# A change to a kernel

A Trainium2 kernel in raw Bass. Each change is traced through the code before it is run; then its result is given, and at the end why.

## The inputs

From the reference program:

~~~python
kernel_name = 'mk_seq_postln_d1_jaxref_r8_83fcb6'
~~~

The reference program's inputs, by name, type and shape:

~~~text
L0_attn_X: float32 [1, 2048, 256]
L0_attn_Wq: float32 [256, 256]
L0_attn_bq: float32 [256]
L0_attn_Wk: float32 [256, 256]
L0_attn_bk: float32 [256]
L0_attn_Wv: float32 [256, 256]
L0_attn_bv: float32 [256]
L0_attn_Wo: float32 [256, 256]
L0_attn_bo: float32 [256]
L0_ffn_w_gate: int8 [256, 1024]
L0_ffn_w_up: int8 [256, 1024]
L0_ffn_w_down: int8 [1024, 256]
L0_ffn_s_gate: float32 [1024]
L0_ffn_s_up: float32 [1024]
L0_ffn_s_down: float32 [256]
~~~

## The kernel

This version passes the check below. Parts that the changes do not touch are left out, as marked.

~~~python
import math
import numpy as np
import concourse.bass as bass
from concourse import mybir
from contextlib import ExitStack
def layer_program(nc, X, Wq, bq, Wk, bk, Wv, bv, Wo, bo, w_gate, w_up, w_down, s_gate, s_up, s_down, out):
    f32, f32r, bf16 = mybir.dt.float32, mybir.dt.float32r, mybir.dt.bfloat16
    i8, i32 = mybir.dt.int8, mybir.dt.int32
    ALU = mybir.AluOpType
    ACT = mybir.ActivationFunctionType
    AXX = mybir.AxisListType.X
    MAX_ACROSS = bass.bass_isa.ReduceOp.max
    P = 128
    S, HID = X.shape[1], X.shape[2]
    NH = 16
    HD = HID // NH
    INTER = s_gate.shape[0]
    KO = HID // P
    TT = S // P
    CW = 512
    CH = S // CW
    TPC = TT // CH
    MT = INTER // P
    HPB = P // HD
    NQ = 4
    QUADS = NH // NQ
    STEPS = CH * QUADS
    UPS = TT
    UW = CW // HD
    SHIFT_ROWS = 2
    PROD = 1 + SHIFT_ROWS
    ROWS = PROD + 3 * HD
    HALF = 64
    VW = HD + 1
    NSLOT = 2
    HALVES = 6
    RESULTS = 6
    SCALE = float(HD) ** -0.5
    SAFE = 40.0
    EPS = 1e-5
    POLY = dict(a=-1.7910860616458801, b=29.463461117307876, c=366.63643517373805, e=3.375058155969141,
                scale=0.0009381183410730146, d=-0.9116985966799364)
    TO_BITS = SCALE * math.log2(math.e) * 2 ** 23
    LOWEST = -126.0 * 2 ** 23
    FRACTION, ONE, EXPONENT, BIAS = 0x007FFFFF, 0x3F800000, 0x7F800000, 0x40000000
    with ExitStack() as ctx:
        KB = 1024
        arena_at = (nc.sbuf_base + 63) // 64 * 64
        place_at = [arena_at]
        def place(name, shape, dt, at=None):
            size = int(np.prod(shape[1:])) * {f32: 4, f32r: 4, i32: 4, bf16: 2, i8: 1}[dt]
            where = place_at[0] if at is None else at
            if at is None:
                place_at[0] += (size + 63) // 64 * 64
            return nc.alloc_sbuf_tensor_at(name, shape, dt, offset=where)
        def region(size):
            at = place_at[0]
            place_at[0] += size
            return at
        x_tok = place("x_tok", [P, TT, HID], f32)
        at = place_at[0]
# ... lines 62 to 82 left out
        exact_flag = place("exact_flag", [P, 1], i32)
        row_max = place("row_max", [P, STEPS, NQ * TPC], f32)
        shift = place("shift", [HALF, SHIFT_ROWS, CW], f32r)
        shift_rest = place("shift_rest", [HALF, CW], f32)
# ... lines 87 to 129 left out
        at_dram = nc.dram_tensor("at_dram", [CH, HD, NH, VW, UW], f32).ap()
        ps = ctx.enter_context(nc.psum_tensor("ps", [P, 8, CW], f32))
        ACC = 6
        def sem(name):
            return ctx.enter_context(nc.semaphore(name))
# ... lines 135 to 163 left out
        norms_reduced = sem("norms_reduced")
        flag_ready = sem("flag_ready")
        gen_loaded = sem("gen_loaded")
        gen_tile = sem("gen_tile")
        gen_scores = sem("gen_scores")
        gen_max = sem("gen_max")
        gen_turned = sem("gen_turned")
        gen_split = sem("gen_split")
        gen_reloaded = sem("gen_reloaded")
        bound_ready = sem("bound_ready")
        bound_zero = sem("bound_zero")
        k_loaded = [sem(f"k_loaded{i}") for i in range(QUADS)]
        q_loaded = [sem(f"q_loaded{i}") for i in range(NSLOT)]
        scores_ready = sem("scores_ready")
        exp_done = sem("exp_done")
        poly_read = sem("poly_read")
        poly_bits = sem("poly_bits")
        poly_exponent = sem("poly_exponent")
        poly_square = sem("poly_square")
        poly_line = sem("poly_line")
        poly_cube = sem("poly_cube")
        poly_done = sem("poly_done")
        pv_done = sem("pv_done")
        attn_saved = sem("attn_saved")
        at_put = [sem(f"at_put{i}") for i in range(2)]
        at_moved = sem("at_moved")
        den_ready = sem("den_ready")
        attn_scaled = sem("attn_scaled")
        ffn_w_ready = sem("ffn_w_ready")
        bo_added = sem("bo_added")
        wo_psum = sem("wo_psum")
        ln1_sum = sem("ln1_sum")
        ln1_stat = sem("ln1_stat")
        ln1_var = sem("ln1_var")
        ln1_rstd = sem("ln1_rstd")
        ln1_mean = sem("ln1_mean")
        ln1_ready = sem("ln1_ready")
        yt_psum = sem("yt_psum")
        yt_hi_ready = sem("yt_hi_ready")
        yt_ready = sem("yt_ready")
        gate_up_psum = sem("gate_up_psum")
        gate_up_free = sem("gate_up_free")
        silu_done = sem("silu_done")
        h_hi_ready = sem("h_hi_ready")
        h_ready = sem("h_ready")
        down_psum = sem("down_psum")
        down_free = sem("down_free")
        ln2_sum = sem("ln2_sum")
        ln2_stat = sem("ln2_stat")
        ln2_gate = sem("ln2_gate")
        ln2_aggr = sem("ln2_aggr")
        ln2_var = sem("ln2_var")
        ln2_rstd = sem("ln2_rstd")
        ln2_ready = sem("ln2_ready")
        tail_scaled = sem("tail_scaled")
        tail_sum = sem("tail_sum")
        tail_stat = sem("tail_stat")
        tail_aggr = sem("tail_aggr")
        tail_var = sem("tail_var")
        tail_rstd = sem("tail_rstd")
        tail_mean = sem("tail_mean")
        tail_normed = sem("tail_normed")
        tail_ready = sem("tail_ready")
        stored = sem("stored")
        block = ctx.enter_context(nc.Block())
        x_view = X.rearrange("a (j d c u) n -> (a j) d u c n", d=CH, c=CH, u=UW)
        out_view = out.rearrange("a (j d c u) n -> (a c) d u j n", d=CH, c=CH, u=UW)
        FFN_BANK = 7
        LAST = CH - 1
        EVEN = 2
        def out_bank(c, b):
            return FFN_BANK if c < LAST else 1 + 2 * b
        def turn_bank(c, ko):
            return FFN_BANK if c < LAST - 1 else 2 * ko
        QK = [(c, k) for c in range(CH) for k in (0, 2, 1, 3)]
        NQK = len(QK)
        QK_BANKS = 4
        X_BANK = 6
        WARM_BANK, WARM_BEFORE, WARM_BEHIND = 5, 24, 8
        V_BANK = [4, 5, 2, 3, 4, 7, 6, 7]
        V_LATE = 6
        NORM_BANK = [6, 7, 0, 1]
        LAST_SQUARES = NQK - 4
        QUERY = 16 * 2 * NQ
        SHIFT = 16 * NQ
        def loaded(s):
            return QUERY + (s // 2) * (QUERY + SHIFT)
        def keys_of(quad):
            return 16 * 2 * NQ * 2 if quad == 0 else 16 * (2 * NQ + 2)
        def poly_tiles(s):
            return [] if s == 0 else [10, 13] if s == 1 else [2, 6, 10, 13]
        def value_order(s):
            behind = {2: 5, 6: 9, 10: 12, 13: 15}
            late = {behind[kt]: kt for kt in poly_tiles(s)}
            others = [kt for kt in range(UPS) if kt not in poly_tiles(s)]
            return [late[i] if i in late else others.pop(0) for i in range(UPS)]
        def slot_of(g):
            return (0, 2, 4, 1, 3, 5)[g % HALVES]
        ORDER = [value_order(s) for s in range(STEPS)]
        BY_POLY = [2 * (UPS * s + kt) for s in range(STEPS) for kt in poly_tiles(s)]
        POLY_NO = {g: n for n, g in enumerate(BY_POLY)}
        def poly_products(g):
            s, kt = g // 2 // UPS, g // 2 % UPS
            return UPS * s + ORDER[s].index(kt) + 1
        def products_of(g):
            return g // 2 + 1
        def part_of(c, k, part):
            if k < 2:
                return qy[:, c, k, part, :]
            return k_part[k - 2][:, part, c * CW:(c + 1) * CW]
        @block.sync
        def _(sp):
            def load_weight(i, w):
                sp.dma_start(w_raw[:, i, :].rearrange("p (k n) -> p k n", k=KO),
                             w.rearrange("(k p) n -> p k n", p=P)).then_inc(w_loaded[i], 16)
            def load_x(j):
                for d in range(CH):
                    sp.dma_start(x_tok[UW * d:UW * (d + 1), TPC * j:TPC * (j + 1), :], x_view[j, d]
                                 ).then_inc(x_loaded[j], 16)
            for d in range(2):
                sp.dma_start(x_tok[UW * d:UW * (d + 1), 0:TPC, :], x_view[0, d]).then_inc(x_loaded[0], 16)
            load_weight(1, Wk)
            load_x(1)
            load_weight(2, Wv)
            load_x(2)
            load_x(3)
            sp.dma_start(bv_b[:], bv.partition_broadcast(P)).then_inc(bv_loaded, 16)
            sp.dma_start(bo_b[:], bo.partition_broadcast(P)).then_inc(bo_loaded, 16)
            sp.dma_start(wo[:], Wo.rearrange("(k p) n -> p k n", p=P)).then_inc(w_loaded[3], 16)
            sp.dma_start(sdown_b[:], s_down.partition_broadcast(P)).then_inc(scales_loaded, 16)
            sp.dma_start(sgate_c[:], s_gate.rearrange("(k p) -> p k", p=P),
                         allow_slow_non_contiguous=True).then_inc(scales_loaded, 16)
            sp.dma_start(sup_c[:], s_up.rearrange("(k p) -> p k", p=P),
                         allow_slow_non_contiguous=True).then_inc(scales_loaded, 16)
            sp.dma_start(down8[:], w_down.rearrange("(k p) n -> p k n", p=P)).then_inc(late_loaded, 16)
            def load_q(s, slot, hh, done):
                h, base, c = NQ * (s % QUADS) + hh, HALF * (hh % 2) + PROD, s // QUADS
                row, ko = HD * (h % HPB), h // HPB
                dst, src = q_slot[slot].bitcast(f32), qy.bitcast(f32)
                sp.dma_start(dst[base:base + 2 * HD, hh // 2, :],
                             src[row:row + HD, c, ko, 0:1, :].to_broadcast([HD, 2, CW])
                             ).then_inc(done, 16)
                sp.dma_start(dst[base + 2 * HD:base + 3 * HD, hh // 2, :],
                             src[row:row + HD, c, ko, 1, :]).then_inc(done, 16)
            def load_k(quad, hh, first=0, last=S):
                h, base = NQ * quad + hh, HALF * (hh % 2) + PROD
                row, ko = HD * (h % HPB), h // HPB
                dst, src = k_stack[quad].bitcast(f32), k_part[ko].bitcast(f32)
                sp.dma_start(dst[base:base + 2 * HD, hh // 2, first:last],
                             src[row:row + HD, 0:2, first:last]).then_inc(k_loaded[quad], 16)
                sp.dma_start(dst[base + 2 * HD:base + 3 * HD, hh // 2, first:last],
                             src[row:row + HD, 0, first:last]).then_inc(k_loaded[quad], 16)
            def load_keys(quad):
                ones = k_stack[0].bitcast(f32)
                for half in range(2):
                    at = HALF * half
                    sp.dma_start(k_stack[quad].bitcast(f32)[at:at + PROD, :, :], ones[at:at + PROD, :, :]
                                 ).then_inc(k_loaded[quad], 16)
                for hh in range(NQ):
                    load_k(quad, hh)
            def load_queries(s, slot, done):
                for hh in range(NQ):
                    load_q(s, slot, hh, done)
            def load_shift(s, slot, done):
                for hh in range(NQ):
                    at, row = HALF * (hh % 2) + 1, NQ * s + hh
                    sp.dma_start(q_slot[slot].bitcast(f32)[at:at + SHIFT_ROWS, hh // 2, :],
                                 shift.bitcast(f32)[row:row + 1, :, :]).then_inc(done, 16)
            def move_out(s):
                c = s // QUADS
                for hh in range(NQ):
                    sp.dma_start(at_dram[c, :, NQ * (s % QUADS) + hh, :, :].rearrange("r d u -> d r u"),
                                 attn_q[s % 2][32 * hh:32 * hh + VW, :, :]).then_inc(at_put[s % 2], 16)
            def move_in(c):
                for i in range(2):
                    sp.wait_ge(at_put[i], 16 * NQ * (QUADS // 2) * (c + 1))
                if c:
                    sp.wait_ge(wo_psum, 2 * c)
                for ko in range(KO):
                    sp.dma_start(at32[:, ko, :, :], at_dram[c, HPB * ko:HPB * (ko + 1), :, :, :]
                                 .rearrange("r h d u -> (r h) d u")).then_inc(at_moved, 16)
            sp.wait_ge(lo_ready, 1)
            load_queries(0, 0, q_loaded[0])
# ... lines 347 to 359 left out
            for quad in range(2):
                sp.wait_ge(k_loaded[quad], keys_of(quad))
            load_keys(3)
            sp.wait_ge(flag_ready, 1)
            need_exact = sp.value_load(exact_flag[0:1, 0:1], min_val=0, max_val=1)
            with sp.If(need_exact > 0):
                sp.wait_ge(q_loaded[0], QUERY)
                for s in range(STEPS):
                    if s:
                        sp.wait_ge(gen_max, s * NQ * TPC + 2)
                    load_queries(s, 0, gen_loaded)
                sp.wait_ge(gen_max, STEPS * NQ * TPC + 2)
                load_queries(0, 0, gen_reloaded)
                sp.wait_ge(gen_split, 3)
                load_shift(0, 0, gen_reloaded)
                load_shift(1, 1, gen_reloaded)
                sp.wait_ge(gen_reloaded, QUERY + 2 * SHIFT)
            sp.wait_ge(v_psum, TT // 2)
            sp.dma_start(gate8[:], w_gate.rearrange("(k p) n -> p k n", p=P)).then_inc(late_loaded, 16)
            sp.dma_start(up8[:], w_up.rearrange("(k p) n -> p k n", p=P)).then_inc(late_loaded, 16)
            for s in range(STEPS):
                if s + NSLOT < STEPS:
                    sp.wait_ge(scores_ready, 2 * UPS * (s + 1))
                    load_queries(s + NSLOT, s % NSLOT, q_loaded[s % NSLOT])
                    load_shift(s + NSLOT, s % NSLOT, q_loaded[s % NSLOT])
                sp.wait_ge(attn_saved, s + 1)
                move_out(s)
                if s % QUADS == QUADS - 1:
                    move_in(s // QUADS)
            for c in range(LAST):
                sp.wait_ge(ln2_ready, 2 * c + 2)
                for d in range(CH):
                    sp.dma_start(out_view[c, d], out_tmp[UW * d:UW * (d + 1), :, :]).then_inc(stored, 16)
            for i in range(TPC):
                if i < TPC - 1:
                    sp.wait_ge(tail_normed, i + 1)
                else:
                    sp.wait_ge(tail_ready, 1)
                for d in range(CH if i < TPC - 1 else 2):
                    sp.dma_start(out_view[LAST, d, :, i, :], out_tmp[UW * d:UW * (d + 1), i, :]).then_inc(stored, 16)
            sp.wait_ge(stored, 16 * CH * (LAST + TPC))
        @block.gpsimd
        def _(pool):
            steps = [0]
            def then(instruction):
                steps[0] += 1
                instruction.then_inc(pool_step, 1)
                pool.wait_ge(pool_step, steps[0])
            then(nc.gpsimd.memset(ident[:], 0.0))
            nc.gpsimd.affine_select(out=ident[:], in_=ident[:], compare_op=ALU.not_equal, fill=1.0, base=0,
                                    pattern=[[-1, P]], channel_multiplier=1).then_inc(consts_ready, 1)
            then(nc.gpsimd.memset(head_sum[:], 1.0))
            then(nc.gpsimd.affine_select(out=head_sum[:], in_=head_sum[:], compare_op=ALU.is_ge, fill=0.0, base=0,
                                         pattern=[[-HD, 32]], channel_multiplier=1))
            nc.gpsimd.affine_select(out=head_sum[:], in_=head_sum[:], compare_op=ALU.is_ge, fill=0.0, base=HD - 1,
                                    pattern=[[HD, 32]], channel_multiplier=-1).then_inc(consts_ready, 1)
            nc.gpsimd.memset(minus_half[:], -0.5).then_inc(warm_ready, 1)
            pool.wait_ge(warm_ready, 1)
            for half in range(2):
                nc.gpsimd.memset(k_stack[0].bitcast(f32)[HALF * half:HALF * half + PROD, :, :], 1.0
                                 ).then_inc(ones_ready, 1)
                pool.wait_ge(ones_ready, half + 1)
            pool.wait_ge(w_ready, 3)
            nc.gpsimd.memset(v_all[:, :, :, HD:VW], 1.0).then_inc(v_ones, 1)
            for n in range(LAST_SQUARES):
                c, k = QK[n]
                part = part_of(c, k, 0).bitcast(f32)
                pool.wait_ge(hi_ready, n + 1)
                nc.gpsimd.tensor_tensor(squares[:, k, c * CW:(c + 1) * CW], part, part, ALU.mult
                                        ).then_inc(squares_pool, 1)
            pool.wait_ge(norms_ready, 3)
            nc.gpsimd.partition_all_reduce(norm_all[:], norm_qk[:], P, MAX_ACROSS).then_inc(norms_reduced, 1)
            pool.wait_ge(bo_loaded, 16)
            pool.wait_ge(xt_ready, 2 * CH)
            for t in range(0, TT, 2):
                nc.gpsimd.tensor_tensor(x_tok[:, t:t + 2, :], x_tok[:, t:t + 2, :],
                                        bo_b[:].unsqueeze(1).to_broadcast([P, 2, HID]), ALU.add
                                        ).then_inc(bo_added, 1)
            def ln1_power(c):
                pool.wait_ge(ln1_var, c + 1)
                nc.gpsimd.tensor_tensor(rstd[:, TPC * c:TPC * (c + 1)], var_eps[:], minus_half[:], ALU.pow
                                        ).then_inc(ln1_rstd, 1)
            pool.wait_ge(late_loaded, 16 * 3)
            for c in range(LAST - 1):
                ln1_power(c)
            pool.wait_ge(scores_ready, 2 * UPS * (STEPS - QUADS + 1))
            nc.gpsimd.tensor_copy(wg[:], gate8[:].bitcast(i8)).then_inc(ffn_w_ready, 1)
            nc.gpsimd.tensor_copy(wu[:], up8[:].bitcast(i8)).then_inc(ffn_w_ready, 1)
            ln1_power(LAST - 1)
            pool.wait_ge(poly_done, len(BY_POLY))
            nc.gpsimd.tensor_copy(wd[:], down8[:].bitcast(i8)).then_inc(ffn_w_ready, 1)
            for c in range(LAST):
                pool.wait_ge(down_free, 2 * c + 2)
                nc.gpsimd.tensor_tensor(r_tmp[:], r_tmp[:], x_by[:, :, c, :], ALU.add).then_inc(ln2_sum, 1)
                pool.wait_ge(ln2_var, c + 1)
                nc.gpsimd.tensor_tensor(rstd[:, 0:TPC], var_eps[:], minus_half[:], ALU.pow).then_inc(ln2_rstd, 1)
                if c == 0:
                    ln1_power(LAST)
            for i in range(TPC):
                pool.wait_ge(tail_var, i + 1)
                nc.gpsimd.tensor_tensor(rstd[:, i:i + 1], var_eps[:, i:i + 1], minus_half[:, 0:1], ALU.pow
                                        ).then_inc(tail_rstd, 1)
        @block.scalar
        def _(act):
            act.dma_start(w_raw[:, 0, :].rearrange("p (k n) -> p k n", k=KO),
                          Wq.rearrange("(k p) n -> p k n", p=P)).then_inc(w_loaded[0], 16)
            for d in range(2, CH):
                act.dma_start(x_tok[UW * d:UW * (d + 1), 0:TPC, :], x_view[0, d]).then_inc(x_loaded[0], 16)
            act.dma_start(bq_c[:], bq.rearrange("(k p) -> p k", p=P),
                          allow_slow_non_contiguous=True).then_inc(bias_loaded, 16)
            act.dma_start(bk_c[:], bk.rearrange("(k p) -> p k", p=P),
                          allow_slow_non_contiguous=True).then_inc(bias_loaded, 16)
            act.wait_ge(warm_ready, 1)
            nc.scalar.activation(warm[:], minus_half[:], ACT.Exp).then_inc(warm_ready, 1)
            def hi_of_w(i):
                act.wait_ge(w_loaded[i], 16)
                nc.scalar.copy(w_hi[:, i, :, :] if i < 2 else wv_hi[:], w_raw[:, i, :].rearrange("p (k n) -> p k n", k=KO)
                               ).then_inc(w_hi_ready, 1)
            def hi_of_x(c):
                for ko in range(KO):
                    t = KO * c + ko
                    act.wait_ge(xt_psum, t + 1)
                    nc.scalar.copy(xt_hi[:, ko, c * CW:(c + 1) * CW], ps[:, X_BANK + ko, :]
                                   ).then_inc(xt_hi_ready, 1)
            hi_of_w(0)
            hi_of_x(0)
            hi_of_w(1)
            hi_of_w(2)
            for n, (c, k) in enumerate(QK):
                b_c = bq_c if k < 2 else bk_c
                if n == 0:
                    act.wait_ge(bias_loaded, 16 * 2)
                act.wait_ge(proj_psum, n + 1)
                nc.scalar.activation(part_of(c, k, 0), ps[:, n % QK_BANKS, :], ACT.Identity,
                                     bias=b_c[:, k % 2:k % 2 + 1]).then_inc(hi_ready, 1)
                if n >= LAST_SQUARES:
                    act.wait_ge(hi_ready, n + 1)
                    nc.scalar.activation(squares[:, k, c * CW:(c + 1) * CW], part_of(c, k, 0).bitcast(f32), ACT.Square
                                         ).then_inc(squares_act, 1)
                if n % 4 == 1 and c + 1 < CH:
                    hi_of_x(c + 1)
            act.wait_ge(v_psum, V_LATE)
            waited = 0
            for g in range(2 * UPS * STEPS):
                ring, first = g % 3, int(g in POLY_NO)
                act.wait_ge(scores_ready, g + 1)
                if g == 3:
                    act.wait_ge(v_psum, TT // 2)
                if g >= HALVES and products_of(g - HALVES) > waited:
                    waited = products_of(g - HALVES)
                    act.wait_ge(pv_done, waited)
                nc.scalar.activation(
                    probs[:, slot_of(g), first:2, :].rearrange("p a b -> p (a b)"),
                    ps[:, 2 * ring + first:2 * ring + 2, :].rearrange("p a b -> p (a b)"),
                    ACT.Exp, bias=0.0, scale=SCALE).then_inc(exp_done, 1)
            act.wait_ge(warm_ready, 2)
            nc.scalar.activation(warm[:], minus_half[:], ACT.Silu)
            act.wait_ge(scales_loaded, 16 * 3)
            def h_high(u):
                act.wait_ge(gate_up_free, u + 1)
                nc.scalar.copy(h_hi[:, u % MT, :], h32[:, u % 2, :]).then_inc(h_hi_ready, 1)
            for u in range(CH * MT):
                act.wait_ge(gate_up_psum, u + 1)
                if u >= 2:
                    act.wait_ge(gate_up_free, u - 1)
                nc.scalar.activation(sg[:, u % 2, :], ps[:, u % 2, :], ACT.Silu, scale=sgate_c[:, u % MT:u % MT + 1]
                                     ).then_inc(silu_done, 1)
                if u % MT:
                    h_high(u - 1)
                if u % MT == MT - 1:
                    h_high(u)
            act.wait_ge(stored, 16 * CH * LAST)
            for i in range(TPC - 1):
                act.wait_ge(tail_mean, i + 1)
                nc.scalar.activation(out_tmp[:, i, :], r_tmp[:, i, :], ACT.Identity, scale=rstd[:, i:i + 1],
                                     bias=neg_mean[:, i:i + 1]).then_inc(tail_normed, 1)
            act.wait_ge(tail_ready, 1)
            for d in range(2, CH):
                act.dma_start(out_view[LAST, d, :, TPC - 1, :], out_tmp[UW * d:UW * (d + 1), TPC - 1, :]
                              ).then_inc(stored, 16)
        @block.vector
        def _(dve):
            steps = [0]
            def then(instruction):
                steps[0] += 1
                instruction.then_inc(dve_step, 1)
                dve.wait_ge(dve_step, steps[0])
# ... lines 547 to 551 left out
            def lo_of_w(i):
                dve.wait_ge(w_hi_ready, i + 1)
                hi, lo = (w_hi[:, i, :, :], w_lo[:, i, :, :]) if i < 2 else (wv_hi[:], wv_lo[:])
                nc.vector.tensor_tensor(lo, w_raw[:, i, :].rearrange("p (k n) -> p k n", k=KO), hi.bitcast(f32),
                                        ALU.subtract).then_inc(w_ready, 1)
            def lo_of_x(c):
                for ko in range(KO):
                    dve.wait_ge(xt_hi_ready, KO * c + ko + 1)
                    nc.vector.tensor_tensor(xt_lo[:, ko, c * CW:(c + 1) * CW], ps[:, X_BANK + ko, :],
                                            xt_hi[:, ko, c * CW:(c + 1) * CW].bitcast(f32), ALU.subtract
                                            ).then_inc(xt_ready, 1)
# ... lines 563 to 566 left out
            for n, (c, k) in enumerate(QK):
                b_c = bq_c if k < 2 else bk_c
                dve.wait_ge(hi_ready, n + 1)
                nc.vector.scalar_tensor_tensor(part_of(c, k, 1), ps[:, n % QK_BANKS, :], b_c[:, k % 2:k % 2 + 1],
# ... lines 571 to 580 left out
            def save_v(p):
                dve.wait_ge(v_psum, p + 1)
                nc.vector.tensor_tensor(
                    v_all[:, 2 * p:2 * p + 2, :, 0:HD],
                    ps[:, V_BANK[p], :].rearrange("p (t h d) -> p t h d", t=2, d=HD),
                    bv_b[:].rearrange("p (h d) -> p h d", d=HD).unsqueeze(1).to_broadcast([P, 2, NH, HD]),
                    ALU.add).then_inc(v_ready, 1)
# ... lines 588 to 595 left out
            def write_bound(slot):
                for half in range(2):
                    row = q_slot[slot][HALF * half:HALF * half + 1, :, :]
                    nc.vector.tensor_scalar(row, row.bitcast(f32), bound_neg[HALF * half:HALF * half + 1, 0:1], None,
                                            ALU.add).then_inc(bound_ready, 1)
# ... lines 601 to 608 left out
            with dve.If(need_exact > 0):
# ... lines 610 to 614 left out
                dve.sem_inc(gen_max, 2)
                with dve.Fori(0, STEPS) as s:
                    dve.wait_ge(gen_loaded, (s + 1) * QUERY)
                    for i in range(NQ * TPC):
# ... lines 619 to 638 left out
            def save_attn(s):
                dve.wait_ge(pv_done, UPS * (s + 1))
                if s >= 2:
                    dve.wait_ge(at_put[s % 2], 16 * NQ * (s // 2))
                nc.vector.tensor_copy(attn_q[s % 2][:], ps[:, ACC, :].rearrange("p (u r) -> p r u", r=HD)
                                      ).then_inc(attn_saved, 1)
            def scale_attn(c):
                dve.wait_ge(at_moved, 16 * KO * (c + 1))
                nc.vector.reciprocal(den[:], at32[:, :, HD, :]).then_inc(den_ready, 1)
                dve.wait_ge(den_ready, c + 1)
                nc.vector.tensor_tensor(at32[:, :, 0:HD, :], at32[:, :, 0:HD, :],
                                        den[:].unsqueeze(2).to_broadcast([P, KO, HD, UW]), ALU.mult
                                        ).then_inc(attn_scaled, 1)
            def ln1_add(c, b):
                bank = out_bank(c, b)
                dve.wait_ge(wo_psum, 2 * c + b + 1)
                nc.vector.tensor_tensor(x_by[:, 2 * b:2 * b + 2, c, :], x_by[:, 2 * b:2 * b + 2, c, :],
                                        ps[:, bank, :].rearrange("p (a b) -> p a b", a=2), ALU.add
                                        ).then_inc(ln1_sum, 1)
            def ln1_stats(c):
                for j in range(TPC):
                    dve.wait_ge(ln1_sum, 2 * c + j // 2 + 1)
                    last = nc.vector.bn_stats(stats[:, TPC * c + j, :], x_by[:, j, c, :])
                last.then_inc(ln1_stat, 1)
            def ln1_variance(c):
                dve.wait_ge(ln1_stat, c + 1)
                for t in range(TPC * c, TPC * (c + 1)):
                    last = nc.vector.bn_aggr(mean_var[:, t, :], stats[:, t, :])
                then(last)
                if c:
                    dve.wait_ge(ln1_rstd, c)
                nc.vector.tensor_scalar(var_eps[:], mean_var[:, TPC * c:TPC * (c + 1), 1], EPS, None, ALU.add
                                        ).then_inc(ln1_var, 1)
            def ln1_scale(c):
                dve.wait_ge(ln1_rstd, c + 1)
                for j in range(TPC):
                    t = TPC * c + j
                    nc.vector.tensor_scalar(x_by[:, j, c, :], x_by[:, j, c, :], mean_var[:, t, 0:1], rstd[:, t:t + 1],
                                            ALU.subtract, ALU.mult).then_inc(ln1_ready, 1)
            def ln1_parts(c, ko):
                bank = turn_bank(c, ko)
                dve.wait_ge(yt_psum, KO * c + ko + 1)
                nc.vector.tensor_copy(qy[:, c, ko, 0, :], ps[:, bank, :]).then_inc(yt_hi_ready, 1)
                dve.wait_ge(yt_hi_ready, KO * c + ko + 1)
                nc.vector.tensor_tensor(qy[:, c, ko, 1, :], ps[:, bank, :], qy[:, c, ko, 0, :].bitcast(f32), ALU.subtract
                                        ).then_inc(yt_ready, 1)
            def exponentials(n):
                g = BY_POLY[n]
                ring, res = g % 3, poly[:, n % RESULTS, :]
                mant_f, bits_f = mant.bitcast(f32), bits.bitcast(f32)
                if n == 0:
                    for quad in range(2, QUADS):
                        dve.wait_ge(k_loaded[quad], keys_of(quad))
                if n:
                    dve.wait_ge(poly_done, n)
                dve.wait_ge(scores_ready, g + 1)
                nc.vector.tensor_scalar(bits[:], ps[:, 2 * ring, :], TO_BITS, LOWEST, ALU.mult, ALU.max
                                        ).then_inc(poly_read, 1)
                dve.wait_ge(poly_read, n + 1)
                nc.vector.tensor_scalar(mant[:], bits[:], FRACTION, ONE, ALU.bitwise_and, ALU.bitwise_or
                                        ).then_inc(poly_bits, 1)
                dve.wait_ge(poly_bits, n + 1)
                nc.vector.tensor_scalar(bits[:], bits[:], EXPONENT, BIAS, ALU.bitwise_and, ALU.bitwise_xor
                                        ).then_inc(poly_exponent, 1)
                if n >= RESULTS:
                    dve.wait_ge(pv_done, poly_products(BY_POLY[n - RESULTS]))
                nc.vector.scalar_tensor_tensor(res, mant_f[:], POLY["a"], mant_f[:], ALU.add, ALU.mult
                                               ).then_inc(poly_square, 1)
                dve.wait_ge(poly_square, 2 * n + 1)
                nc.vector.tensor_scalar(mant_f[:], mant_f[:], POLY["e"], POLY["scale"], ALU.add, ALU.mult
                                        ).then_inc(poly_line, 1)
                nc.vector.scalar_tensor_tensor(res, res, POLY["b"], res, ALU.add, ALU.mult
                                               ).then_inc(poly_square, 1)
                dve.wait_ge(poly_square, 2 * n + 2)
                dve.wait_ge(poly_line, n + 1)
                nc.vector.scalar_tensor_tensor(res, res, POLY["c"], mant_f[:], ALU.add, ALU.mult
                                               ).then_inc(poly_cube, 1)
                dve.wait_ge(poly_exponent, n + 1)
                dve.wait_ge(poly_cube, n + 1)
                nc.vector.scalar_tensor_tensor(res, res, POLY["d"], bits_f[:], ALU.add, ALU.mult
                                               ).then_inc(poly_done, 1)
            dve.wait_ge(bo_added, TT // 2)
            for s in range(STEPS):
                c = s // QUADS - 1
                if s:
                    save_attn(s - 1)
                tiles = [POLY_NO[2 * (UPS * s + kt)] for kt in poly_tiles(s)]
                stage = s % QUADS
                if s < 2:
                    for n in tiles:
                        exponentials(n)
                    continue
                exponentials(tiles[0])
                if c >= 0 and stage == 1:
                    scale_attn(c)
                if c >= 0 and stage == 2:
                    ln1_add(c, 0)
                if c >= 0 and stage == 3:
                    ln1_add(c, 1)
                if c >= 1 and stage == 0:
                    ln1_parts(c - 1, 0)
                exponentials(tiles[1])
                if c >= 0 and stage == 3:
                    ln1_stats(c)
                if c >= 1 and stage == 0:
                    ln1_parts(c - 1, 1)
                exponentials(tiles[2])
                if c >= 0 and stage == 3:
                    ln1_variance(c)
                exponentials(tiles[3])
                if c >= 0 and stage == 3:
                    ln1_scale(c)
            save_attn(STEPS - 1)
            dve.wait_ge(scales_loaded, 16 * 3)
            def scale_down(c):
                for b in range(2):
                    dve.wait_ge(down_psum, c * TPC + 2 * b + 2)
                    nc.vector.tensor_tensor(r_tmp[:, 2 * b:2 * b + 2, :], ps[:, 4 + 2 * b:6 + 2 * b, 0:HID],
                                            sdown_b[:].unsqueeze(1).to_broadcast([P, 2, HID]), ALU.mult
                                            ).then_inc(down_free, 1)
            def ln2_stats(c, b):
                dve.wait_ge(ln2_sum, c + 1)
                for i in range(2 * b, 2 * b + 2):
                    last = nc.vector.bn_stats(stats[:, i, :], r_tmp[:, i, :])
                last.then_inc(ln2_stat, 1)
            def ln2_variance(c):
                dve.wait_ge(ln2_stat, 2 * c + 2)
                for i in range(TPC):
                    last = nc.vector.bn_aggr(mean_var[:, i, :], stats[:, i, :])
                last.then_inc(ln2_aggr, 1)
                dve.wait_ge(ln2_aggr, c + 1)
                nc.vector.tensor_scalar(var_eps[:], mean_var[:, 0:TPC, 1], EPS, None, ALU.add).then_inc(ln2_var, 1)
            def ln2_scale(c, b):
                dve.wait_ge(ln2_rstd, c + 1)
                if c and b == 0:
                    dve.wait_ge(stored, 16 * CH * c)
                for i in range(2 * b, 2 * b + 2):
                    last = nc.vector.tensor_scalar(out_tmp[:, i, :], r_tmp[:, i, :], mean_var[:, i, 0:1],
                                                   rstd[:, i:i + 1], ALU.subtract, ALU.mult)
                last.then_inc(ln2_ready, 1)
            def h_low(u):
                dve.wait_ge(h_hi_ready, u + 1)
                nc.vector.tensor_tensor(h_lo[:, u % MT, :], h32[:, u % 2, :], h_hi[:, u % MT, :].bitcast(f32),
                                        ALU.subtract).then_inc(h_ready, 1)
            for c in range(CH):
                for m in range(MT):
                    u = c * MT + m
                    if c and m == 0:
                        scale_down(c - 1)
                    if c == 1 and m == 0:
                        ln1_add(LAST, 0)
                        ln1_add(LAST, 1)
                    dve.wait_ge(silu_done, u + 1)
                    if u >= 2:
                        dve.wait_ge(h_ready, u - 1)
                    nc.vector.scalar_tensor_tensor(h32[:, u % 2, :], ps[:, 2 + u % 2, :], sup_c[:, m:m + 1],
                                                   sg[:, u % 2, :], ALU.mult, ALU.mult).then_inc(gate_up_free, 1)
                    if m:
                        h_low(u - 1)
                    if m == MT - 1:
                        h_low(u)
                    if c and m in (2, 3):
                        ln2_stats(c - 1, m - 2)
                    if c and m == 4:
                        ln2_variance(c - 1)
                    if c and m in (5, 6):
                        ln2_scale(c - 1, m - 5)
                if c == 0:
                    ln1_parts(LAST - 1, 0)
                    ln1_parts(LAST - 1, 1)
                    scale_attn(LAST)
                if c == 1:
                    ln1_stats(LAST)
                    ln1_variance(LAST)
                    ln1_scale(LAST)
                if c == 2:
                    ln1_parts(LAST, 0)
                    ln1_parts(LAST, 1)
            def tail_stats(i):
                dve.wait_ge(down_psum, LAST * TPC + i + 1)
                nc.vector.tensor_tensor(r_tmp[:, i, :], ps[:, 4 + i, 0:HID], sdown_b[:], ALU.mult
                                        ).then_inc(tail_scaled, 1)
                dve.wait_ge(tail_scaled, i + 1)
                nc.vector.tensor_tensor(r_tmp[:, i, :], r_tmp[:, i, :], x_by[:, i, LAST, :], ALU.add
                                        ).then_inc(tail_sum, 1)
                dve.wait_ge(tail_sum, i + 1)
                nc.vector.bn_stats(stats[:, i, :], r_tmp[:, i, :]).then_inc(tail_stat, 1)
                dve.wait_ge(tail_stat, i + 1)
                nc.vector.bn_aggr(mean_var[:, i, :], stats[:, i, :]).then_inc(tail_aggr, 1)
                dve.wait_ge(tail_aggr, i + 1)
                nc.vector.tensor_scalar(var_eps[:, i:i + 1], mean_var[:, i, 1:2], EPS, None, ALU.add
                                        ).then_inc(tail_var, 1)
            def tail_mean_of(i):
                dve.wait_ge(tail_rstd, i + 1)
                nc.vector.scalar_tensor_tensor(neg_mean[:, i:i + 1], mean_var[:, i, 0:1], -1.0, rstd[:, i:i + 1],
                                               ALU.mult, ALU.mult).then_inc(tail_mean, 1)
            tail_stats(0)
            for i in range(1, TPC):
                tail_stats(i)
                tail_mean_of(i - 1)
# ... lines 839 to 844 left out
        def _(pe):
            def keep_busy(count):
                for _ in range(count):
                    nc.tensor.transpose(ps[:, WARM_BANK, 0:P], ident[:], ident[:])
# ... lines 849 to 851 left out
            def turn_x(j):
                pe.wait_ge(x_loaded[j], 16 * CH)
                if j:
                    pe.wait_ge(xt_ready, KO * j)
                for ko in range(KO):
                    turned = ps[:, X_BANK + ko, :].rearrange("p (d c u) -> p c d u", c=CH, u=UW)
                    for c in range(CH):
                        last = nc.tensor.transpose(turned[:, c, :, :], x_by[:, j, c, ko * P:(ko + 1) * P], ident[:])
                    last.then_inc(xt_psum, 1)
            turn_x(0)
            keep_busy(WARM_BEHIND)
            def products(dst, hi_w, lo_w, hi_x, lo_x, first=False):
                terms = [(w, x, ko) for w, x in ((hi_w, hi_x), (hi_w, lo_x), (lo_w, hi_x)) for ko in range(KO)]
                for n, (w, x, ko) in enumerate(terms):
                    if first and n == KO:
                        pe.wait_ge(xt_ready, KO)
                        pe.wait_ge(w_ready, 1)
                    last = nc.tensor.matmul(dst, w(ko), x(ko), start=(n == 0), stop=(n == len(terms) - 1))
                return last
            for n, (c, k) in enumerate(QK):
                if n == 0:
                    pe.wait_ge(xt_hi_ready, KO)
                    pe.wait_ge(w_hi_ready, 1)
                else:
                    pe.wait_ge(xt_ready, KO * (c + 1))
                    pe.wait_ge(w_ready, 2)
# ... lines 878 to 886 left out
            def norms(n):
                k = QK[NQK - 4 + n][1]
                pe.wait_ge(squares_act, n + 1)
                pe.wait_ge(squares_pool, LAST_SQUARES - 3 + n)
                if n >= 2:
                    pe.wait_ge(lo_ready, NQK - 5 + n)
                for c in range(CH):
                    last = nc.tensor.matmul(ps[32 * c:32 * c + 32, NORM_BANK[n], :], head_sum[:],
                                            squares[:, k, c * CW:(c + 1) * CW], start=True, stop=True)
                if n % 2:
                    last.then_inc(norms_psum, 1)
# ... lines 898 to 923 left out
            with pe.If(need_exact > 0):
# ... lines 925 to 931 left out
                with pe.Fori(0, CH) as c:
                    for quad in range(QUADS):
                        with pe.Fori(0, TPC) as t:
                            pe.wait_ge(gen_tile, ((c * QUADS + quad) * TPC + t) * 2 + 2)
                            for hh in range(NQ):
# ... lines 937 to 943 left out
                                last.then_inc(gen_scores, 1)
                pe.wait_ge(gen_max, STEPS * NQ * TPC + 2)
                for t in range(TPC):
                    nc.tensor.transpose(ps[0:HALF, 0, t * P:(t + 1) * P],
# ... lines 948 to 951 left out
            def scores(g):
                u, p = g // 2, g % 2
                s, kt, ring = u // UPS, u % UPS, g % 3
                slot = s % NSLOT
                if kt == 0 and p == 0:
# ... lines 957 to 965 left out
                elif g < 3:
                    pe.wait_ge(v_ready, 3 + g)
                else:
                    pe.wait_ge(exp_done, g - 2)
                    if g - 3 in POLY_NO:
# ... lines 971 to 977 left out
            def prob_times_v(u):
                s, kt = u // UPS, u % UPS
                if u == 0:
                    pe.wait_ge(v_ones, 1)
# ... lines 982 to 984 left out
                elif kt == 0:
                    pe.wait_ge(attn_saved, s)
                tiles = [ORDER[s][kt], kt, kt, kt]
                pairs = [2 * (UPS * s + tiles[hh]) + hh // 2 for hh in range(NQ)]
                pe.wait_ge(exp_done, 1 + max(pairs[i] for i in range(NQ) if i or pairs[0] not in POLY_NO))
                if pairs[0] in POLY_NO:
                    pe.wait_ge(poly_done, POLY_NO[pairs[0]] + 1)
                for hh in range(NQ):
                    g = pairs[hh]
                    if hh == 0 and g in POLY_NO:
                        prob = poly[:, POLY_NO[g] % RESULTS, :]
                    else:
                        prob = probs[:, slot_of(g), hh % 2, :]
                    last = nc.tensor.matmul(ps[32 * hh:32 * hh + VW, ACC, :],
                                            v_all[:, tiles[hh], NQ * (s % QUADS) + hh, :],
                                            prob, start=(kt == 0), stop=(kt == TT - 1))
                last.then_inc(pv_done, 1)
            def project_out(c, j):
                if j == 0:
# ... lines 1004 to 1019 left out
            def turn_y(c, ko):
                bank = turn_bank(c, ko)
                if ko == 0 and c >= LAST - 1:
                    pe.wait_ge(gate_up_free, MT - 1 if c < LAST else 3 * MT - 1)
                if ko == 0:
                    pe.wait_ge(ln1_ready, TPC * (c + 1))
                elif c < LAST - 1:
                    pe.wait_ge(yt_ready, KO * c + 1)
                for j in range(TPC):
                    last = nc.tensor.transpose(ps[:, bank, j * P:(j + 1) * P], x_by[:, j, c, ko * P:(ko + 1) * P],
                                               ident[:])
                last.then_inc(yt_psum, 1)
            UNITS = UPS * STEPS
            for u in range(UNITS):
# ... lines 1034 to 1039 left out
                if u >= 2:
                    prob_times_v(u - 2)
                s, kt = u // UPS, u % UPS
                c, stage = s // QUADS - 1, s % QUADS
                if c >= 0 and stage in (1, 2) and kt in (8, 15):
# ... lines 1045 to 1050 left out
            def down(u):
                c, m = u // MT, u % MT
                pe.wait_ge(h_ready, u + 1)
                if u == 0:
                    pe.wait_ge(ffn_w_ready, 3)
                    pe.wait_ge(attn_saved, STEPS)
                if m == 0 and c:
                    pe.wait_ge(down_free, 2 * c)
                for i in range(TPC):
                    last = down_tile(m, i)
                    if m == MT - 1:
                        last.then_inc(down_psum, 1)
            def down_tile(m, i):
                for j, h in enumerate((h_hi, h_lo)):
                    last = nc.tensor.matmul(ps[:, 4 + i, 0:HID], h[:, m, i * P:(i + 1) * P], wd[:, m, :],
                                            start=(m == 0 and j == 0), stop=(m == MT - 1 and j == 1))
                return last
            for u in range(CH * MT):
                c, m = u // MT, u % MT
# ... lines 1070 to 1074 left out
                if m == 0 and c:
                    pe.wait_ge(yt_ready, KO * (CH if c == LAST else LAST))
                if m == 0 and c < LAST:
                    pe.wait_ge(yt_ready, KO * (c + 1))
# ... lines 1079 to 1086 left out
                if m == MT - 1 and c in (0, LAST - 1):
                    turn_y(LAST if c else LAST - 1, 0)
                    turn_y(LAST if c else LAST - 1, 1)
                if m == MT - 1 and c < LAST:
                    for b in range(c * MT, (c + 1) * MT):
# ... lines 1092 to 1103 left out
_INS = ['L0_attn_X', 'L0_attn_Wq', 'L0_attn_bq', 'L0_attn_Wk', 'L0_attn_bk', 'L0_attn_Wv', 'L0_attn_bv', 'L0_attn_Wo',
        'L0_attn_bo', 'L0_ffn_w_gate', 'L0_ffn_w_up', 'L0_ffn_w_down', 'L0_ffn_s_gate', 'L0_ffn_s_up', 'L0_ffn_s_down']
def kernel(**inputs):
# ... lines 1107 to 1110 left out
    for name in _INS:
# ... lines 1112 to 1115 left out
        args.append(nc.dram_tensor(f"in_{name}", a.shape, mybir.dt.from_np(a.dtype), kind="ExternalInput").ap())
    shape = np.shape(inputs['L0_attn_X'])
    args.append(nc.dram_tensor("out_0", shape, mybir.dt.float32, kind="ExternalOutput").ap())
    layer_program(nc, *args)
    r = _run(nc, [arrays], core_ids=[0])
    return r.results[0]["out_0"]
~~~

## The check

Each version is built for the chip and then run in the instruction-level simulator with its race detector on. The run must end, and the outputs must be finite and agree with the reference within bounds. A version can fail by a data race, a semaphore race, a deadlock, NaN or inf, wrong values, a read of memory that it has not written, or a refusal by the build. The simulator fills memory that was never written with NaN and refuses most reads of bytes that still belong to an earlier tile.

## Change 1, to the kernel above

~~~diff
--- before.py
+++ after.py
@@ -251,9 +251,9 @@
         def keys_of(quad):
             return 16 * 2 * NQ * 2 if quad == 0 else 16 * (2 * NQ + 2)
         def poly_tiles(s):
-            return [] if s == 0 else [10, 13] if s == 1 else [2, 6, 10, 13]
+            return [] if s == 0 else [10, 13] if s == 1 else [2, 5, 8, 11, 14] if s in (2, 3, 4) else [2, 6, 10, 13]
         def value_order(s):
-            behind = {2: 5, 6: 9, 10: 12, 13: 15}
+            behind = ({2: 4, 5: 7, 8: 10, 11: 13, 14: 15} if len(poly_tiles(s)) == 5 else {2: 5, 6: 9, 10: 12, 13: 15})
             late = {behind[kt]: kt for kt in poly_tiles(s)}
             others = [kt for kt in range(UPS) if kt not in poly_tiles(s)]
             return [late[i] if i in late else others.pop(0) for i in range(UPS)]
@@ -447,6 +447,7 @@
             nc.gpsimd.tensor_copy(wu[:], up8[:].bitcast(i8)).then_inc(ffn_w_ready, 1)
             ln1_power(LAST - 1)
             pool.wait_ge(poly_done, len(BY_POLY))
+            pool.wait_ge(pv_done, UPS * STEPS)
             nc.gpsimd.tensor_copy(wd[:], down8[:].bitcast(i8)).then_inc(ffn_w_ready, 1)
             for c in range(LAST):
                 pool.wait_ge(down_free, 2 * c + 2)
@@ -745,7 +746,8 @@
                 exponentials(tiles[2])
                 if c >= 0 and stage == 3:
                     ln1_variance(c)
-                exponentials(tiles[3])
+                for n in tiles[3:]:
+                    exponentials(n)
                 if c >= 0 and stage == 3:
                     ln1_scale(c)
             save_attn(STEPS - 1)
~~~

### Trace

1. The diff, hunk by hunk.
- `poly_tiles`: steps 2, 3 and 4 get `[2, 5, 8, 11, 14]`. This feeds `BY_POLY`, `POLY_NO`, ring `poly`, the half-writes of `probs`, and the semaphores `poly_*`.
- `value_order`: a second `behind` map for five tiles, changing `ORDER` and so the reads by `prob_times_v`.
- Pool: an added wait on `pv_done` at `UPS * STEPS` before the copy to `wd`.
- Vector: `exponentials(tiles[3])` becomes a loop over `tiles[3:]`.

2. Sizes: TT = 16 and STEPS = 16. `BY_POLY` has 2 + 3*5 + 11*4 = 61 entries, against 58. Step 1 numbers 0–1, step 2 numbers 2–6, step 3 numbers 7–11, step 4 numbers 12–16, step 5 starts at 17. Every consumer uses the lists, except the Vector loop. It issues `tiles[0]`, `tiles[1]`, `tiles[2]` and the rest, so all five run in order. Step 1 takes the `s < 2` branch. `poly_done` therefore reaches 61, which is what Pool's `len(BY_POLY)` expects.

3. The order for five tiles: the late places are 4→2, 7→5, 10→8, 13→11, 15→14, and the eleven others fill the rest. The result is 0,1,3,4,2,6,7,5,9,10,8,12,13,11,15,14, a permutation of 16. Step 1 has length 2, so it keeps the old map, as do steps 5 on, and no key is missing.

4. Does PE read `probs` before ACT writes it? At place 14 head 0 uses tile 15, so its pair is 32s+30. The wait is `exp_done, 1 + max(...)` = 32s+31, which covers it. At place 2, tile 3 gives pair 32s+6, wait 32s+7. At poly places `pairs[0] in POLY_NO` drops the first pair and waits `poly_done` for it instead. The other heads use `kt` itself; for pair 2 of place 4 the wait is 32s+10. Covered.

5. Does ACT overwrite a half that PE still needs? ACT waits `products_of(g - HALVES)`, meaning that the product at the old tile's own index is done. Head 0's non-poly tiles are read at places 3→2, 4→3, 6→5, 7→6, 9→8, 10→9, 12→11, 13→12, 15→14, none later than its index. The late tiles 2, 5, 8, 11, 14 come from `poly`, not `probs`; ACT's `first` skips that half. The slot guard closes this.

6. The `poly` ring of six: `exponentials(n)` waits `pv_done, poly_products(BY_POLY[n - RESULTS])` before its first write of `res`. For n = 7 (step 3, tile 2) the earlier number 1 is step 1, tile 13 at place 15: wait 32. For n = 8, number 2 is step 2, tile 2 at place 4: wait 37. For n = 12, number 6 is step 2, tile 14: wait 48. For n = 17, number 11 is step 3, tile 14: wait 64. Each is the product that read the slot. `mant` and `bits` are single, but `dve.wait_ge(poly_done, n)` separates successive uses.

7. Can the PSUM score bank be reused while Vector reads it? `scores(g)` waits `exp_done, g - 2` and then tests `g - 3 in POLY_NO`; the wait behind that test is left out. The test itself picks up the new numbers.

8. Is there a cycle at the end of a step? For step 2, tile 14 is pair 92. Vector reads it before `save_attn(2)`, which follows at the start of step 3. The last product, 47, is issued by `prob_times_v(u - 2)` at u = 49, and needs number 6's `poly_done` (7). That number needs `pv_done` of number 0 (step 1, tile 10, place 12: 29), long past. Pair 95 is the last of step 2, and pairs 96–99 have `g - 3` = 93–96, none of them poly, so they wait for no later polynomial. ACT at pair 96 needs product count 46, reached before product 47. The exact score lead sits in left-out lines and is not guessed at. No cycle in the printed lines.

9. Does other Vector work collide? At s = 4, c = 0 and stage 0, so none of `scale_attn`, `ln1_add` or `ln1_parts` is issued. From s = 5 there are four tiles, so `tiles[3:]` is one call before `ln1_scale`, as before.

10. Pool's added wait needs `pv_done` = 256, the same count that `save_attn(15)` awaits. Products of step 15 could depend on Pool through `ln1_power(LAST - 2)`, but that stands before the wait. The third `ffn_w_ready` is first needed in `down(0)`, after attention. PE increments `pv_done` alone and never clears it, so no ambiguity and no cycle. Whatever `wd` overlays, the wait only delays its write.

11. Values: three more head-0 tiles per quad group use the same polynomial that already serves four tiles per step, with its constants unchanged and both factors of the softmax taken from the same weights. A drift past the bounds is not indicated.

12. The riskiest new access is the reuse of a `poly` slot with five tiles per step, closed by the wait on `poly_products(BY_POLY[n - RESULTS])`. No fault was found, so the forecast is that the version passes, with the left-out waits of `scores` the remaining doubt.

Verdict before the run: it passes the check (chance of passing: 88 in 100).

### Result

The version passed the check. It also gave the right result on a Trainium2 chip.

## Why change 1 passed

A near version failed with a data race:

~~~text
RaceCondition: Single-core race (core 0)
READ(poly_92) without proper synchronization with prior op WRITE(wd_87) which is Pool instruction #43, but this READ is only synchronized with Pool instructions through #39.
Prior Instruction I-775 :  PL TensorCopy wait:S[poly_done]>=61 out=[dt.float32r@wd_87_set:[[2048, 128], [1, 2048]]] in=[dt.int8@down8_54_set:[[2048, 128], [1, 2048]]]  update:S[ffn_w_ready]++1
[cut]
~~~

From that version to this one:

~~~diff
--- before.py
+++ after.py
@@ -448,4 +448,5 @@
             ln1_power(LAST - 1)
             pool.wait_ge(poly_done, len(BY_POLY))
+            pool.wait_ge(pv_done, UPS * STEPS)
             nc.gpsimd.tensor_copy(wd[:], down8[:].bitcast(i8)).then_inc(ffn_w_ready, 1)
             for c in range(LAST):
~~~

The easiest break is Pool's copy into `wd`. The near version's message shows a `READ(poly_92)` racing with `WRITE(wd_87)`, so `wd` shares bytes with `poly`; the placement itself is left out. The near version waited only for `poly_done`>=61. That semaphore counts Vector's finished polynomial writes; it does not say that PE has read them. PE reads `poly` in `prob_times_v`, and the last result, tile 13 of step 15, is read at place 15, the last product.

`pool.wait_ge(pv_done, UPS * STEPS)` closes this. 16 * 16 = 256, and each product group increments `pv_done` once, on its last matmul. The Trainium skill says matmuls complete in program order, so 256 covers every head-0 read of `poly`. That rule comes from the code and the skill page; the overlap comes from the message.

The kernel before the change, which also passed, had only `pool.wait_ge(poly_done, len(BY_POLY))` right before this copy. Its 58 results put the last two in slots 2 and 3 (56 and 57 modulo 6); with 61 results the last two, 59 and 60, fall in slots 5 and 0. Likely `wd` covers part of the ring that the old late reads missed, so the new numbering exposed the race. The slots that `wd` overlays are not printed.

The trace in hindsight. Step 10 decided it only in part: it found the added wait harmless and free of a cycle, but with "Whatever `wd` overlays, the wait only delays its write" it never said that the wait is what keeps PE's last `poly` reads ahead of the copy. Step 12 instead named slot reuse inside the ring as the riskiest access.

Step 11 is false in "three more head-0 tiles per quad group": each of steps 2, 3 and 4 gains one tile, three in the whole run (61 against 58).

Steps 7 and 8 left the waits in `scores` open; the pass settles them for this simulator run, and the chip run gave the right result.

To carry over. When a change alters how many results go through a ring whose bytes a later buffer may reuse, recheck which slots hold the last results and whether the later writer waits for their readers' completion, not only for the producer's.
